# A change to a kernel

A Trainium2 kernel in raw Bass. Each change is traced through the code before it is run; then its result is given, and at the end why.

## The inputs

From the reference program:

~~~python
kernel_name = 'mk_hybrid_d2_jaxref_r4_56f1ab'
~~~

The reference program's inputs, by name, type and shape:

~~~text
L0_attn_a_x: float32 [1, 4096, 256]
L0_attn_a_W_qkv: float32 [768, 256]
L0_attn_a_W_o: float32 [256, 256]
L0_attn_b_W_Q: float32 [256, 256]
L0_attn_b_W_K: float32 [256, 256]
L0_attn_b_W_V: float32 [256, 256]
L0_attn_b_W_O: float32 [256, 256]
L0_ffn_W_exp: float32 [256, 1024]
L0_ffn_b_exp: float32 [1024]
L0_ffn_up_weights: float32 [10, 512, 2, 2]
L0_ffn_up_bias: float32 [1024]
L0_ffn_down_weights: float32 [10, 512, 2, 2]
L0_ffn_W_con: float32 [1024, 256]
L0_ffn_b_con: float32 [256]
L0_ffn_down_bias: float32 [256]
L1_attn_a_Wq: float32 [256, 1024]
L1_attn_a_Wk: float32 [256, 1024]
L1_attn_a_Wv: float32 [256, 1024]
L1_attn_a_Wo: float32 [1024, 256]
L1_attn_a_bo: float32 [256]
L1_attn_b_Wq: float32 [256, 256]
L1_attn_b_bq: float32 [256]
L1_attn_b_Wdown: float32 [256, 64]
L1_attn_b_bdown: float32 [64]
L1_attn_b_Wup: float32 [64, 512]
L1_attn_b_bup: float32 [512]
L1_attn_b_Wout: float32 [256, 256]
L1_attn_b_bout: float32 [256]
L1_ffn_w_gate: int32 [768, 256]
L1_ffn_w_up: int32 [768, 256]
L1_ffn_w_down: int32 [256, 768]
~~~

## The kernel

This version passes the check below. Parts that the changes do not touch are left out, as marked.

~~~python
from contextlib import ExitStack
import concourse.bass as bass
from concourse import mybir
F32 = mybir.dt.float32
BF16 = mybir.dt.bfloat16
I32 = mybir.dt.int32
ACT = mybir.ActivationFunctionType
ALU = mybir.AluOpType
AX = mybir.AxisListType
P = 128
BANK = 512
S = 4096
D = 256
# ... lines 14 to 17 left out
CHUNK = 512
TPC = CHUNK // P
CHUNKS = S // CHUNK
# ... lines 21 to 25 left out
DMA = 16
class Head:
    def __init__(self, turn, r):
        self.turn, self.r = turn, r
    def at(self, per_head, c):
        return self.turn * (3 * per_head) + (self.r * per_head + c)
    def past(self, per_head, c):
        return self.at(per_head, c + 1)
# ... lines 34 to 38 left out
    def index(self):
# ... lines 40 to 49 left out
def begin_at_one(sp, *semaphores):
    for s in semaphores:
        sp.sem_inc(s, 1)
# ... lines 53 to 65 left out
def attention(nc, sem, tag, q_parts, k_parts, v_cols_dram, heads_out, consts, beside=None):
# ... lines 67 to 71 left out
    work = [sum(job[2] for job in jobs[:j + 1]) for j in range(len(jobs))]
# ... lines 73 to 76 left out
    with ExitStack() as ctx:
# ... lines 78 to 107 left out
        def _(sp):
            def load(h):
                q, k, n, full = q_rows[:, h.slot, :], k_rows[:, h.slot, :], h.index, loaded[h.slot]
                sp.dma_start(q[0:3 * HD], q_parts[n]).then_inc(full, DMA)
                sp.dma_start(k[0:3 * HD], k_parts[n][0].partition_broadcast(3)).then_inc(full, DMA)
                sp.dma_start(q[3 * HD:5 * HD], q_parts[n][0:2]).then_inc(full, DMA)
                sp.dma_start(k[3 * HD:5 * HD], k_parts[n][1].partition_broadcast(2)).then_inc(full, DMA)
                sp.dma_start(q[5 * HD:6 * HD], q_parts[n][0]).then_inc(full, DMA)
                sp.dma_start(k[5 * HD:6 * HD], k_parts[n][2]).then_inc(full, DMA)
                sp.dma_start(v_cols[:, h.slot], v_cols_dram[n]).then_inc(full, DMA)
# ... lines 118 to 122 left out
            def store_out(h, s):
                sp.wait_ge(acc_read, h.at(2, s + 3))
                for c in range(4):
                    q0, row = (4 * s + c) * BANK, 32 * (3 - c if s else c)
                    sp.dma_start(heads_out[h.index][:, q0:q0 + BANK],
                                 out_t[row:row + HD + 1, s, :]).then_inc(out_stored[s], DMA)
            def step(h, loads, last):
                if loads:
                    sp.wait_ge(pv_done, h.at(T, NE))
                    load(h.next(2))
# ... lines 133 to 137 left out
            begin_at_one(sp, first_read, shift_stored, *out_stored)
            load(Head(0, 0))
            load(Head(0, 1))
# ... lines 141 to 226 left out
        def _(act):
            def exponentials(h, g):
# ... lines 229 to 233 left out
            def step(h, last):
                for g in range(R):
                    if g + 1 < R:
                        exponentials(h, g + 1)
                    elif not last:
                        exponentials(h.next(1), 0)
                    if g in COPIES:
                        copy_out(h, g)
            def copy_out(h, g):
                s = COPIES.index(g)
                act.wait_ge(out_stored[s], h.past(4 * DMA, 0))
                act.wait_ge(pv_done, h.at(T, NE + 4 * g + 4))
                nc.scalar.copy(out_t[:, s, :], acc_ps[:, s, :]).then_inc(acc_read, 1)
            act.sem_inc(exp_ready, NS)
            act.sem_inc(pv_done, NE)
            exponentials(Head(0, 0), 0)
# ... lines 250 to 282 left out
class Chunk:
    def __init__(self, turn, parity):
        self.turn, self.r = turn, parity
    def at(self, per_chunk, c):
        return self.turn * (2 * per_chunk) + (self.r * per_chunk + c)
    def past(self, per_chunk, c):
        return self.at(per_chunk, c + 1)
    def next(self):
        return Chunk(self.turn, self.r + 1)
    @property
    def index(self):
        return self.turn * 2 + self.r
    @property
    def parity(self):
        return self.r % 2
def each_chunk(eng, ahead, work, before=None):
    def step(n):
        if before:
            before(n.next())
        work(n, lambda: ahead(n.next()))
    if before:
        before(Chunk(0, 0))
    ahead(Chunk(0, 0))
    with eng.Fori(0, CHUNKS // 2 - 1) as turn:
        for r in range(2):
            step(Chunk(turn, r))
    step(Chunk(CHUNKS // 2 - 1, 0))
    work(Chunk(CHUNKS // 2 - 1, 1), nothing)
def two_ahead(eng, load, work):
    load(Chunk(0, 0))
# ... lines 313 to 322 stand in the diff
        self.nc, self.ctx, self.tag, self.new_sem = nc, ctx, tag, sem
    def sb(self, name, shape, dt=F32):
        return self.ctx.enter_context(self.nc.sbuf_tensor(f"{self.tag}_{name}", shape, dt))
    def ps(self, name, shape):
        return self.ctx.enter_context(self.nc.psum_tensor(f"{self.tag}_{name}", shape, F32))
    def sem(self, name):
        return self.new_sem(f"{self.tag}_{name}")
def by_chunk(x):
    return x.rearrange("(n t p) d -> n p t d", t=TPC, p=P)
class Normed:
    def __init__(self, st, x, ident):
        self.st, self.nc, self.x, self.ident = st, st.nc, by_chunk(x), ident
        self.raw = st.sb("raw", [P, 2, TPC, D])
        self.normed = st.sb("normed", [P, TPC, D])
        self.stats = st.sb("stats", [P, TPC, 6])
        self.moments = st.sb("moments", [P, TPC, 2])
        self.variance = st.sb("variance", [P, TPC])
        self.inverse = st.sb("inverse", [P, TPC])
        self.power_of = st.sb("power_of", [P, TPC])
        self.xt = st.sb("xt", [P, 2, DK, CHUNK])
        self.turned_ps = st.ps("turned_ps", [P, DK, CHUNK])
        self.x_loaded = [st.sem("x_loaded0"), st.sem("x_loaded1")]
        self.stats_ready = st.sem("stats_ready")
        self.passed = st.sem("passed")
        self.moments_ready = st.sem("moments_ready")
        self.variance_ready = st.sem("variance_ready")
        self.inverse_ready = st.sem("inverse_ready")
        self.normed_ready = st.sem("normed_ready")
        self.turned_ready = st.sem("turned_ready")
        self.xt_ready = st.sem("xt_ready")
        self.from_one = (self.normed_ready, self.turned_ready, self.xt_ready)
    def load(self, sp, n):
        sp.dma_start(self.raw[:, n.parity], self.x[n.index]).then_inc(self.x_loaded[n.parity], DMA)
# ... lines 356 to 362 left out
    def normalise(self, dve, n):
        self.measure(dve, n)
        self.apply(dve, n)
    def measure(self, dve, n):
        raw = self.raw[:, n.parity]
        dve.wait_ge(self.x_loaded[n.parity], n.turn * DMA + (n.r // 2 + 1) * DMA)
        for t in range(TPC):
            self.nc.vector.bn_stats(self.stats[:, t, :], raw[:, t, :]).then_inc(self.stats_ready, 1)
# ... lines 371 to 377 left out
    def apply(self, dve, n):
        raw = self.raw[:, n.parity]
        dve.wait_ge(self.inverse_ready, n.at(1, 2))
        dve.wait_ge(self.turned_ready, n.past(DK, 0))
        for t in range(TPC):
            self.nc.vector.tensor_scalar(self.normed[:, t, :], raw[:, t, :], self.moments[:, t, 0:1],
                                         self.inverse[:, t:t + 1], ALU.subtract, ALU.mult).then_inc(self.normed_ready, 1)
    def turn(self, pe, n):
        pe.wait_ge(self.normed_ready, n.past(TPC, TPC))
        pe.wait_ge(self.xt_ready, n.past(DK, 0))
        for k in range(DK):
            for t in range(TPC):
                done = pe.transpose(self.turned_ps[:, k, t * P:(t + 1) * P], self.normed[:, t, k * P:(k + 1) * P],
                                    self.ident[:, :])
            done.then_inc(self.turned_ready, 1)
    def copy(self, act, n):
        for k in range(DK):
            act.wait_ge(self.turned_ready, n.past(DK, k + 1))
            self.nc.scalar.copy(self.xt[:, n.parity, k, :], self.turned_ps[:, k, :]).then_inc(self.xt_ready, 1)
def turn_weights(nc, sem, tag, ident, matrices):
# ... lines 398 to 404 left out
    with ExitStack() as ctx:
        st = Stage(nc, sem, ctx, tag)
        N = 4
        raw = [st.sb(f"raw{i}", [P, D]) for i in range(N)]
# ... lines 409 to 417 left out
        def _(sp):
            for i, (src, _, factor) in enumerate(pieces):
                if i >= N:
                    sp.wait_ge(turned_ready, i - N + 1)
                sp.dma_start((raw if factor is None else raw_int)[i % N][:, :], src).then_inc(piece_loaded[i % N], DMA)
        @block.vector
        def _(dve):
            for i, (_, _, factor) in enumerate(pieces):
                if factor is not None:
# ... lines 427 to 429 left out
                    nc.vector.tensor_scalar(raw[i % N][:, :], raw_int[i % N][:, :], factor, None,
                                            ALU.mult).then_inc(dequantised, 1)
        @block.tensor
        def _(pe):
            for i, (_, _, factor) in enumerate(pieces):
# ... lines 435 to 440 left out
                for k in range(DK):
                    done = pe.transpose(turned_ps[:, i % N, k * P:(k + 1) * P], raw[i % N][:, k * P:(k + 1) * P],
# ... lines 443 to 445 left out
        def _(act):
            for i, (_, dst, _) in enumerate(pieces):
# ... lines 448 to 450 left out
                nc.scalar.copy(turned[:, i % N].rearrange("p k r -> p (k r)"),
# ... lines 452 to 460 left out
def project(nc, sem, tag, x, ident, q_parts, k_parts, v_cols_dram, weights, rotary=None):
    with ExitStack() as ctx:
        st = Stage(nc, sem, ctx, tag)
        front = Normed(st, x, ident)
# ... lines 465 to 493 left out
        def _(sp):
            begin_at_one(sp, v_stored, *parts_stored, *cut_done, *front.from_one)
            for w, src in zip((wq, wk, wv), weights):
                sp.dma_start(w[:, :, :], src.rearrange("(k p) n -> p k n", p=P)).then_inc(w_loaded, DMA)
            def ahead(n, first=False):
                sp.wait_ge(front.normed_ready, n.past(TPC, 0))
                front.load(sp, n)
                if partner_w:
                    if not first:
                        sp.wait_ge(pair_read, n.at(4, -2))
                    for i in range(2):
                        sp.dma_start(cos_sin[:, n.parity, i, :], rotary[i].rearrange("p (n s) -> n p s", s=CHUNK)[n.index]
                                     ).then_inc(table_loaded[n.parity], DMA)
            def work(n, ahead_next):
                ahead_next()
                sp.wait_ge(v_read, n.at(2, 4))
                sp.dma_start(v_cols_dram.rearrange("h p (n t) c -> n p h (t c)", t=TPC)[n.index],
                             v_tiles[:, :, :, :].rearrange("p h t c -> p h (t c)")).then_inc(v_stored, DMA)
                for u, (kind, m) in enumerate(UNITS):
                    b = u % 2
                    sp.wait_ge(cut_done[b], n.past(2, u // 2 + 1))
                    sp.sem_inc(passed[2], 1)
                    dst = (q_parts, k_parts)[kind].rearrange("a (m p) (n s) -> n m p a s", p=P, s=CHUNK)[n.index][m]
                    sp.dma_start(dst, parts[:, b]).then_inc(parts_stored[b], DMA)
            ahead(Chunk(0, 0), True)
            with sp.Fori(0, CHUNKS // 2 - 1) as turn:
                for r in range(2):
                    work(Chunk(turn, r), lambda: ahead(Chunk(turn, r + 1)))
            work(Chunk(CHUNKS // 2 - 1, 0), lambda: ahead(Chunk(CHUNKS // 2 - 1, 1)))
            work(Chunk(CHUNKS // 2 - 1, 1), nothing)
            sp.wait_ge(v_stored, 1 + CHUNKS * DMA)
            for b in range(2):
                sp.wait_ge(parts_stored[b], 1 + CHUNKS * 2 * DMA)
# ... lines 527 to 553 left out
            def work(n, ahead_next):
                ahead_next()
                cut(pool, n, 1)
                cut(pool, n, 3)
# ... lines 558 to 563 left out
            def work(n, ahead_next):
                xt = front.xt[:, n.parity]
                pe.wait_ge(front.xt_ready, n.past(DK, DK))
                for i in range(2):
                    pe.wait_ge(v_read, n.at(2, i + 1))
                    for j in range(2):
                        t = 2 * i + j
                        for k in range(DK):
                            done = pe.matmul(v_ps[:, i, j * D:(j + 1) * D], xt[:, k, t * P:(t + 1) * P], wv[:, k, :],
                                             start=k == 0, stop=k == DK - 1)
                    done.then_inc(v_ready, 1)
                for u in range(4):
                    if u == 3:
                        ahead_next()
                    pair(n, u, xt)
# ... lines 579 to 589 left out
        def _(act):
# ... lines 591 to 593 left out
            def work(n, ahead_next):
                act.wait_ge(v_stored, n.past(DMA, 0))
                for i in range(2):
                    act.wait_ge(v_ready, n.at(2, i + 1))
                    nc.scalar.copy(v_tiles[:, :, 2 * i:2 * i + 2, 0:HD].rearrange("p h t c -> p t h c"),
                                   v_ps[:, i, :].rearrange("p (t h c) -> p t h c", t=2, h=H)).then_inc(v_read, 1)
                if not partner_w:
                    for u in range(4):
                        b = u % 2
                        if u == 3:
                            ahead_next()
                        act.wait_ge(pair_ready, n.at(4, u + 1))
                        act.wait_ge(cut_done[b], n.past(2, u // 2))
                        nc.scalar.copy(value[:, b], pair_ps[:, b, 0, :]).then_inc(pair_read, 1)
                else:
                    ahead_next()
            each_chunk(act, lambda n: front.copy(act, n), work)
# ... lines 611 to 617 left out
            def work(n, ahead_next):
                for u, (kind, m) in enumerate(UNITS):
                    b = u % 2
                    if partner_w:
                        dve.wait_ge(pair_ready, n.at(4, u + 1))
                        dve.wait_ge(cut_done[b], n.past(2, u // 2))
                        if u == 0:
                            dve.wait_ge(table_loaded[n.parity], n.turn * 2 * DMA + (n.r // 2 + 1) * 2 * DMA)
                        for i, rot in enumerate((rot_a, rot_b)):
                            table = cos_sin[:, n.parity, i, :]
                            done = nc.vector.tensor_tensor(rot[:, b], pair_ps[:, b, i, :], table, ALU.mult)
                        done.then_inc(pair_read, 1)
                    if u == 2:
                        ahead_next()
                    if b == 0:
                        cut(dve, n, u)
            dve.wait_ge(v_tiles_set, 2)
            each_chunk(dve, lambda n: front.apply(dve, n), work, before=lambda n: front.measure(dve, n))
def merge_heads(nc, sem, tag, x, x_out, heads_out, w_out):
    with ExitStack() as ctx:
        st = Stage(nc, sem, ctx, tag)
        w = st.sb("w", [P, DK, D])
        spread = st.sb("spread", [H, DK, P])
        raw = st.sb("raw", [P, 2, TPC, D])
# ... lines 642 to 647 left out
        y_ps = st.ps("y_ps", [P, 2, BANK])
# ... lines 649 to 652 left out
        y_stored = [st.sem("y_stored0"), st.sem("y_stored1")]
# ... lines 654 to 656 left out
        def _(sp):
            begin_at_one(sp, scaled_ready, spread_ready, y_added, *y_stored)
            sp.dma_start(w[:, :, :], w_out.rearrange("(k p) n -> p k n", p=P)).then_inc(w_loaded, DMA)
            def load(n):
                full = loaded[n.parity]
                sp.dma_start(raw[:, n.parity], by_chunk(x)[n.index]).then_inc(full, DMA)
                cut = heads_out.rearrange("h r (n s) -> n h r s", s=CHUNK)[n.index]
                for m in range(DK):
                    sp.dma_start(rows[:, n.parity, m, :], cut[m * H // 2:(m + 1) * H // 2, 0:HD, :]).then_inc(full, DMA)
                sp.dma_start(sums[:, n.parity, :], cut[:, HD, :]).then_inc(full, DMA)
            def work(n, load_later):
                sp.wait_ge(y_added, n.past(2, 2))
                sp.dma_start(by_chunk(x_out)[n.index], y[:, n.parity]).then_inc(y_stored[n.parity], DMA)
                load_later()
            two_ahead(sp, load, work)
            for b in range(2):
                sp.wait_ge(y_stored[b], 1 + CHUNKS // 2 * DMA)
# ... lines 674 to 685 left out
        def _(pe):
# ... lines 687 to 694 left out
            def work(n, ahead_next):
                pe.wait_ge(scaled_ready, n.past(DK, DK))
                pe.wait_ge(y_added, n.past(2, 0))
                for i in range(2):
                    if i == 1:
                        ahead_next()
                    for j in range(2):
                        t = 2 * i + j
                        for m in range(DK):
                            done = pe.matmul(y_ps[:, i, j * D:(j + 1) * D], scaled[:, n.parity, m, t * P:(t + 1) * P],
                                             w[:, m, :], start=m == 0, stop=m == DK - 1)
                    done.then_inc(y_ready, 1)
            each_chunk(pe, ahead, work)
        @block.vector
        def _(dve):
# ... lines 710 to 717 left out
            def work(n, ahead_next):
                ahead_next()
                dve.wait_ge(y_stored[n.parity], 1 + n.turn * DMA + n.r // 2 * DMA)
                for i in range(2):
                    dve.wait_ge(y_ready, n.at(2, i + 1))
                    nc.vector.tensor_tensor(y[:, n.parity, 2 * i:2 * i + 2, :].rearrange("p t d -> p (t d)"), y_ps[:, i, :],
                                            raw[:, n.parity, 2 * i:2 * i + 2, :].rearrange("p t d -> p (t d)"),
                                            ALU.add).then_inc(y_added, 1)
            each_chunk(dve, ahead, work)
def feed_forward(nc, sem, tag, x, x_out, ident, hidden, w_in, w_gate, w_down, in_bias=None, out_biases=()):
    M = hidden // P
    gated = w_gate is not None
    with ExitStack() as ctx:
        st = Stage(nc, sem, ctx, tag)
        front = Normed(st, x, ident)
# ... lines 733 to 742 left out
        y_ps = st.ps("y_ps", [P, 2, BANK])
# ... lines 744 to 748 left out
        y_stored = [st.sem("y_stored0"), st.sem("y_stored1")]
# ... lines 750 to 760 left out
        def _(sp):
            begin_at_one(sp, y_added, *y_stored, *front.from_one)
# ... lines 763 to 765 left out
            def work(n, load_later):
                sp.wait_ge(y_added, n.past(2, 2))
                sp.dma_start(by_chunk(x_out)[n.index], y[:, n.parity]).then_inc(y_stored[n.parity], DMA)
                load_later()
            two_ahead(sp, lambda n: front.load(sp, n), work)
            for b in range(2):
                sp.wait_ge(y_stored[b], 1 + CHUNKS // 2 * DMA)
        @block.gpsimd
        def _(pool):
# ... lines 775 to 779 left out
            def work(n, ahead_next):
                ahead_next()
                if out_biases:
                    pool.wait_ge(front.normed_ready, n.past(TPC, TPC))
                    flat_x = front.raw[:, n.parity].rearrange("p (i t) d -> p i (t d)", i=2)
                    for i in range(2):
                        pool.tensor_tensor(flat_x[:, i, :], flat_x[:, i, :], bias_out[:, 0, :], ALU.add).then_inc(biased, 1)
                        pool.wait_ge(biased, n.at(2, i + 1))
            each_chunk(pool, lambda n: front.power(pool, n), work)
        @block.tensor
        def _(pe):
            pe.wait_ge(w_loaded, W_LOADS)
            def work(n, ahead_next):
# ... lines 793 to 803 left out
                for i in range(2):
                    for j in range(2):
                        t = 2 * i + j
                        for m in range(M):
                            if i == 0 and j == 0:
                                pe.wait_ge(act_ready, n.at(M, m + 3))
                            done = pe.matmul(y_ps[:, i, j * D:(j + 1) * D], act_t[:, m, t * P:(t + 1) * P], wd[:, m, :],
# ... lines 811 to 814 left out
        def _(act):
            act.wait_ge(w_loaded, W_LOADS)
            act.sem_inc(act_ready, 2)
            def work(n, ahead_next):
                for m in range(M):
                    act.wait_ge(up_ready, n.at(M, m + 1))
                    if gated:
                        act.wait_ge(act_ready, n.at(M, m + 1))
                        nc.scalar.activation(silu_t[:, m % 2, :], up_ps[:, m % 2, 0, :], ACT.Silu).then_inc(silu_ready, 1)
                    else:
                        nc.scalar.activation(act_t[:, m, :], up_ps[:, m % 2, 0, :], ACT.Gelu,
                                             bias=bias_in[:, m:m + 1]).then_inc(act_ready, 1)
                ahead_next()
            each_chunk(act, lambda n: front.copy(act, n), work)
        @block.vector
        def _(dve):
            def work(n, ahead_next):
                for m in range(M if gated else 0):
                    if m == M - 2:
                        ahead_next()
                    dve.wait_ge(silu_ready, n.at(M, m + 1))
                    nc.vector.tensor_tensor(act_t[:, m, :], up_ps[:, m % 2, 1, :], silu_t[:, m % 2, :],
                                            ALU.mult).then_inc(act_ready, 1)
                if not gated:
                    ahead_next()
                if out_biases:
                    dve.wait_ge(biased, n.at(2, 2))
                dve.wait_ge(y_stored[n.parity], 1 + n.turn * DMA + n.r // 2 * DMA)
                for i in range(2):
                    dve.wait_ge(y_ready, n.at(2, i + 1))
                    nc.vector.tensor_tensor(y[:, n.parity, 2 * i:2 * i + 2, :].rearrange("p t d -> p (t d)"), y_ps[:, i, :],
                                            front.raw[:, n.parity, 2 * i:2 * i + 2, :].rearrange("p t d -> p (t d)"),
                                            ALU.add).then_inc(y_added, 1)
            each_chunk(dve, lambda n: front.normalise(dve, n), work)
# ... lines 849 to 853 left out
def linear_state(nc, sem, tag, x, ident, w_k, w_v, state_out):
    with ExitStack() as ctx:
        st = Stage(nc, sem, ctx, tag)
        front = Normed(st, x, ident)
# ... lines 858 to 877 left out
        def _(sp):
            begin_at_one(sp, state_added, *front.from_one)
            sp.dma_start(wk[:, :, :], w_k.rearrange("(k p) n -> p k n", p=P)).then_inc(w_loaded, DMA)
            sp.dma_start(wv[:, :, :], w_v.rearrange("(k p) n -> p k n", p=P)).then_inc(w_loaded, DMA)
            def ahead(n):
                sp.wait_ge(front.normed_ready, n.past(TPC, 0))
                front.load(sp, n)
# ... lines 885 to 934 left out
        def _(act):
# ... lines 936 to 938 left out
            def work(n, ahead_next):
                for t in range(TPC):
                    for f in range(HALVES):
                        act.wait_ge(low_ready, n.at(TPC * HALVES, HALVES * t + f + 1))
                        nc.scalar.activation(low[:, f, :], low[:, f, :], ACT.Exp).then_inc(exp_ready, 1)
                    act.wait_ge(products, n.at(TPC, t + 1))
                    for f in range(HALVES):
                        act.wait_ge(v_ready, n.at(TPC * HALVES, HALVES * t + f + 1))
                        nc.scalar.copy(v_ones[:, t % 2, f * HL // 2:(f + 1) * HL // 2, 0:EL],
                                       v_ps[:, :].rearrange("p (h c) -> p h c", c=EL)).then_inc(v_copied, 1)
                ahead_next()
            each_chunk(act, lambda n: front.copy(act, n), work)
        @block.vector
        def _(dve):
# ... lines 953 to 974 left out
            each_chunk(dve, lambda n: front.normalise(dve, n), work)
            dve.wait_ge(state_added, 1 + CHUNKS * 3)
# ... lines 977 to 982 left out
def linear_output(nc, sem, tag, x, x_out, ident, w_q, state_in, w_out, bias):
    with ExitStack() as ctx:
        st = Stage(nc, sem, ctx, tag)
        front = Normed(st, x, ident)
# ... lines 987 to 998 left out
        y_ps = st.ps("y_ps", [P, 2, BANK])
# ... lines 1000 to 1005 left out
        y_stored = [st.sem("y_stored0"), st.sem("y_stored1")]
# ... lines 1007 to 1009 left out
        def _(sp):
            begin_at_one(sp, z_copied, out_ready, top_ready, y_added, *y_stored, *front.from_one)
# ... lines 1012 to 1016 left out
            def work(n, load_later):
                sp.wait_ge(y_added, n.past(2, 2))
                sp.dma_start(by_chunk(x_out)[n.index], y[:, n.parity]).then_inc(y_stored[n.parity], DMA)
                load_later()
            two_ahead(sp, lambda n: front.load(sp, n), work)
            for b in range(2):
                sp.wait_ge(y_stored[b], 1 + CHUNKS // 2 * DMA)
        @block.gpsimd
        def _(pool):
# ... lines 1026 to 1029 left out
            def work(n, ahead_next):
                ahead_next()
                pool.wait_ge(front.normed_ready, n.past(TPC, TPC))
                flat_x = front.raw[:, n.parity].rearrange("p (i t) d -> p i (t d)", i=2)
                for i in range(2):
                    pool.tensor_tensor(flat_x[:, i, :], flat_x[:, i, :], bias_all[:, :], ALU.add).then_inc(biased, 1)
                    pool.wait_ge(biased, n.at(2, i + 1))
            each_chunk(pool, lambda n: front.power(pool, n), work)
        @block.tensor
        def _(pe):
# ... lines 1040 to 1046 left out
            def work(n, ahead_next):
# ... lines 1048 to 1060 left out
                for i in range(2):
                    for j in range(2):
                        t = 2 * i + j
                        for a in range(PAIRS):
                            if i == 0 and j == 0:
                                pe.wait_ge(out_ready, n.past(PAIRS, a + 1))
                            done = pe.matmul(y_ps[:, i, j * D:(j + 1) * D], outs[:, a, t * P:(t + 1) * P], wo[:, a, :],
# ... lines 1068 to 1071 left out
        def _(act):
            act.wait_ge(eps_set, 1)
            def work(n, ahead_next):
                def exp(a):
                    act.wait_ge(low_ready, n.at(PAIRS, a + 1))
                    nc.scalar.activation(low[:, a % 2, :], low[:, a % 2, :], ACT.Exp).then_inc(exp_ready, 1)
                exp(0)
                for a in range(PAIRS):
                    if a + 1 < PAIRS:
                        exp(a + 1)
                    act.wait_ge(z_ready, n.at(PAIRS, a + 1))
                    if a > 1:
                        act.wait_ge(out_ready, n.past(PAIRS, a - 1))
                    nc.scalar.activation(z[:, a % 2, :], z_ps[:, :], ACT.Identity, bias=eps[:, 0:1]).then_inc(z_copied, 1)
                ahead_next()
            each_chunk(act, lambda n: front.copy(act, n), work)
        @block.vector
        def _(dve):
            dve.sem_inc(phi_ready, 2)
            def work(n, ahead_next):
# ... lines 1092 to 1115 left out
                dve.wait_ge(y_stored[n.parity], 1 + n.turn * DMA + n.r // 2 * DMA)
                for i in range(2):
                    dve.wait_ge(y_ready, n.at(2, i + 1))
                    nc.vector.tensor_tensor(y[:, n.parity, 2 * i:2 * i + 2, :].rearrange("p t d -> p (t d)"), y_ps[:, i, :],
                                            front.raw[:, n.parity, 2 * i:2 * i + 2, :].rearrange("p t d -> p (t d)"),
                                            ALU.add).then_inc(y_added, 1)
            each_chunk(dve, lambda n: front.normalise(dve, n), work)
# ... lines 1123 to 1125 left out
class Tile:
    def __init__(self, turn, r):
        self.turn, self.r = turn, r
# ... lines 1129 to 1136 left out
    def chunk(self):
        return Chunk(self.turn, self.r // TPC)
def each_tile(eng, steps, ahead):
    def body(turn, r, present=lambda r: True):
        for lag, step in steps:
            if present(r - lag):
                step(Tile(turn, r - lag))
    ahead(Chunk(0, 0))
    for r in range(TPC):
        if r == TPC - 1:
            ahead(Chunk(0, 1))
        body(0, r, lambda r: r >= 0)
    with eng.Fori(0, CHUNKS // 2 - 1) as turn:
        for r in range(TPC, TPC + TURN):
            if r % TPC == TPC - 1:
                ahead(Chunk(turn, r // TPC + 1))
            body(turn, r)
    for r in range(TPC, TURN + max(lag for lag, _ in steps)):
        body(CHUNKS // 2 - 1, r, lambda r: r < TURN)
def attention_over_heads(nc, sem, tag, x, x_out, ident, weights, rotary):
    Wq, bq, Wdown, bdown, Wup, bup, Wout, bout = weights
    with ExitStack() as ctx:
        st = Stage(nc, sem, ctx, tag)
        front = Normed(st, x, ident)
# ... lines 1161 to 1164 left out
        b_down = st.sb("b_down", [LATENT, 1])
        cos_sin = st.sb("cos_sin", [P, 2, TILES, HD])
        latent = st.sb("latent", [LATENT + 1, 2, CHUNK])
        rot_a, rot_b = st.sb("rot_a", [P, 2 * D]), st.sb("rot_b", [P, 2 * D])
        qk = st.sb("qk", [P, 2, 2 * D])
        v_t = st.sb("v_t", [P, 2, H, HD])
        score_terms = st.sb("score_terms", [P, 2, H, H, HD])
        scores = st.sb("scores", [P, 2, H, H])
        exps = st.sb("exps", [P, 2, H, H])
        probs = st.sb("probs", [P, 2, H, H])
        out_terms = st.sb("out_terms", [P, 2, H, H, HD])
        row_max, row_sum = st.sb("row_max", [P, H]), st.sb("row_sum", [P, H])
        over = st.sb("over", [P, H])
        attended_t = st.sb("attended_t", [P, 2, DK, P])
        y = st.sb("y", [P, 2, TPC, D])
        qk_ps = st.ps("qk_ps", [P, 2, BANK])
        v_ps, latent_ps = st.ps("v_ps", [P, D]), st.ps("latent_ps", [LATENT, CHUNK])
        back_ps, y_ps = st.ps("back_ps", [P, DK, P]), st.ps("y_ps", [P, D])
        w_loaded, ones_set = st.sem("w_loaded"), st.sem("ones_set")
        latent_ready, latent_read = st.sem("latent_ready"), st.sem("latent_read")
        qk_ready, v_ready, v_copied = st.sem("qk_ready"), st.sem("v_ready"), st.sem("v_copied")
        products_made = st.sem("products_made")
        qk_rotated = st.sem("qk_rotated")
        terms_made, scores_made = st.sem("terms_made"), st.sem("scores_made")
        max_made, shifted, exp_made = st.sem("max_made"), st.sem("shifted"), st.sem("exp_made")
        sum_made, over_made = st.sem("sum_made"), st.sem("over_made")
        probs_made = st.sem("probs_made")
# ... lines 1192 to 1197 stand in the diff
                 (b_down[:, :], bdown.rearrange("(p o) -> p o", o=1)),
                 (b_rows[:, 0, :], bq.rearrange("(o n) -> o n", o=1)), (b_rows[:, 1, :], bout.rearrange("(o n) -> o n", o=1)),
                 (cos_sin[:, 0], rotary[0]), (cos_sin[:, 1], rotary[1])]
        for i in range(2):
            loads.append((w_up[0:LATENT, i, :].rearrange("p (h c) -> p h c", c=HD),
                          Wup.rearrange("p (h two c) -> two p h c", two=2, c=HD)[i]))
            loads.append((w_up[LATENT:LATENT + 1, i, :].rearrange("p (h c) -> p h c", c=HD),
                          bup.rearrange("(o h two c) -> two o h c", o=1, two=2, c=HD)[i]))
        W_LOADS = len(loads) * DMA
# ... lines 1207 to 1222 stand in the diff
            eng.wait_ge(v_copied, i.at(3))
            eng.wait_ge(back_ready, i.at(1))
            p = probs[:, i.slot, :, heads].rearrange("p h (g o) -> p g h o", o=1).broadcast_to(shape)
            v = v_t[:, i.slot, heads, :].rearrange("p g (o d) -> p g o d", o=1).broadcast_to(shape)
            eng.tensor_tensor(out_terms[:, i.slot, heads], p, v, ALU.mult).then_inc(out_terms_made[half], 1)
        @block.gpsimd
        def _(pool):
            front.start_power(pool)
            pool.memset(ones[:, :], 1.0).then_inc(ones_set, 1)
            pool.wait_ge(ones_set, 1)
            pool.memset(latent[LATENT:LATENT + 1, :, :], 1.0).then_inc(ones_set, 1)
            pool.wait_ge(ones_set, 2)
            pool.sem_inc(terms_made, 2)
            pool.sem_inc(out_terms_made[1], 2)
            def multiply_qk(i):
                pool.wait_ge(qk_rotated, i.at(3))
                pool.wait_ge(scores_made, i.at(1))
                q = qk[:, i.slot, 0:D].rearrange("p (h o d) -> p h o d", o=1, d=HD).broadcast_to([P, H, H, HD])
                k = qk[:, i.slot, D:2 * D].rearrange("p (o g d) -> p o g d", o=1, d=HD).broadcast_to([P, H, H, HD])
                pool.tensor_tensor(score_terms[:, i.slot], q, k, ALU.mult).then_inc(terms_made, 1)
                pool.wait_ge(terms_made, i.at(3))
            def multiply_v(i):
                pool.wait_ge(probs_made, i.at(3))
                multiply(pool, i, 1)
                pool.wait_ge(out_terms_made[1], i.at(3))
            each_tile(pool, [(0, multiply_qk), (2, multiply_v)], lambda n: front.power(pool, n))
        @block.tensor
        def _(pe):
# ... lines 1251 to 1253 left out
            def make_latent(n):
                pe.wait_ge(front.xt_ready, n.past(DK, DK))
                pe.wait_ge(latent_read, n.past(1, 0))
# ... lines 1257 to 1259 left out
                done.then_inc(latent_ready, 1)
            def project_tile(i):
                n, tokens = i.chunk, slice(i.r % TPC * P, (i.r % TPC + 1) * P)
                if i.r % TPC == 0:
                    make_latent(n)
                pe.wait_ge(qk_rotated, i.at(1))
                for k in range(DK):
                    pe.matmul(qk_ps[:, i.slot, 0:D], front.xt[:, n.parity, k, tokens], wq[:, k, :], start=k == 0, stop=False)
                pe.matmul(qk_ps[:, i.slot, 0:D], ones[:, :], b_rows[:, 0, :], start=False, stop=True)
                pe.wait_ge(latent_read, n.past(1, 1))
                pe.matmul(qk_ps[:, i.slot, D:2 * D], latent[:, n.parity, tokens], w_up[:, 0, :],
                          start=True, stop=True).then_inc(qk_ready, 1)
                pe.wait_ge(v_copied, i.at(2))
                pe.matmul(v_ps[:, :], latent[:, n.parity, tokens], w_up[:, 1, :],
                          start=True, stop=True).then_inc(v_ready, 1)
            def turn_back(i):
                pe.wait_ge(out_terms_made[0], i.at(1))
                pe.wait_ge(out_terms_made[1], i.at(3))
                pe.wait_ge(back_copied, i.at(2))
                for k in range(DK):
                    for g in range(H):
                        done = pe.matmul(back_ps[:, k, :], out_terms[:, i.slot, g, k * H // 2:(k + 1) * H // 2, :]
                                         .rearrange("p h d -> p (h d)"), ident[:, :], start=g == 0, stop=g == H - 1)
                done.then_inc(back_ready, 1)
            def project_out(i):
                pe.wait_ge(back_copied, i.at(3))
                pe.wait_ge(y_added, i.at(2))
# ... lines 1287 to 1293 stand in the diff
            act.sem_inc(v_copied, 2)
            act.sem_inc(back_copied, 2)
            def copy_latent(n):
                act.wait_ge(latent_ready, n.at(1, 1))
                nc.scalar.activation(latent[0:LATENT, n.parity, :], latent_ps[:, :], ACT.Identity,
                                     bias=b_down[:, 0:1]).then_inc(latent_read, 1)
            def copy_v(i):
                if i.r % TPC == 0:
                    copy_latent(i.chunk)
                act.wait_ge(v_ready, i.at(1))
                act.wait_ge(back_ready, i.at(1))
                nc.scalar.copy(v_t[:, i.slot, :, :].rearrange("p g d -> p (g d)"), v_ps[:, :]).then_inc(v_copied, 1)
            def exponentials(i):
                act.wait_ge(shifted, i.at(1))
                act.wait_ge(probs_made, i.at(1))
                nc.scalar.activation(exps[:, i.slot, :, :], scores[:, i.slot, :, :], ACT.Exp,
                                     scale=HD ** -0.5).then_inc(exp_made, 1)
# ... lines 1311 to 1317 stand in the diff
            dve.sem_inc(qk_rotated, 2)
            dve.sem_inc(scores_made, 2)
            dve.sem_inc(probs_made, 2)
            dve.sem_inc(y_added, 2)
            def rotate(i):
                def halves(t):
                    return t.rearrange("p (h two j) -> p h two j", two=2, j=HD // 2)
                dve.wait_ge(qk_ready, i.at(1))
                dve.wait_ge(qk_rotated, i.at(2))
                both = qk_ps[:, i.slot, :]
                tile = bass.ds(i.turn * TURN + i.r, 1)
                nc.vector.tensor_tensor(rot_a[:, :].rearrange("p (h d) -> p h d", d=HD),
                                        both.rearrange("p (h d) -> p h d", d=HD),
                                        cos_sin[:, 0, tile, :].broadcast_to([P, 2 * H, HD]),
                                        ALU.mult).then_inc(products_made, 1)
                for half in range(2):
                    nc.vector.tensor_tensor(halves(rot_b[:, :])[:, :, half, :], halves(both)[:, :, 1 - half, :],
                                            cos_sin[:, 1, tile, half * HD // 2:(half + 1) * HD // 2]
                                            .broadcast_to([P, 2 * H, HD // 2]),
                                            ALU.mult).then_inc(products_made, 1)
                dve.wait_ge(products_made, i.steps(3, 3))
                dve.wait_ge(terms_made, i.at(1))
                nc.vector.tensor_tensor(qk[:, i.slot, :], rot_a[:, :], rot_b[:, :], ALU.add).then_inc(qk_rotated, 1)
            def shift_scores(i):
                dve.wait_ge(terms_made, i.at(3))
                nc.vector.tensor_reduce(scores[:, i.slot, :, :], score_terms[:, i.slot], AX.X, ALU.add).then_inc(scores_made, 1)
                dve.wait_ge(scores_made, i.at(3))
                nc.vector.tensor_reduce(row_max[:, :], scores[:, i.slot, :, :], AX.X, ALU.max).then_inc(max_made, 1)
                dve.wait_ge(max_made, i.at(1))
                nc.vector.tensor_tensor(scores[:, i.slot, :, :], scores[:, i.slot, :, :],
                                        row_max[:, :].rearrange("p (h o) -> p h o", o=1).broadcast_to([P, H, H]),
                                        ALU.subtract).then_inc(shifted, 1)
            def attend(i):
                dve.wait_ge(exp_made, i.at(1))
                nc.vector.tensor_reduce(row_sum[:, :], exps[:, i.slot, :, :], AX.X, ALU.add).then_inc(sum_made, 1)
                dve.wait_ge(sum_made, i.at(1))
                nc.vector.reciprocal(over[:, :], row_sum[:, :]).then_inc(over_made, 1)
                dve.wait_ge(over_made, i.at(1))
                dve.wait_ge(back_ready, i.at(1))
                nc.vector.tensor_tensor(probs[:, i.slot, :, :], exps[:, i.slot, :, :],
                                        over[:, :].rearrange("p (h o) -> p h o", o=1).broadcast_to([P, H, H]),
                                        ALU.mult).then_inc(probs_made, 1)
                dve.wait_ge(probs_made, i.at(3))
                multiply(dve, i, 0)
            def add_y(i):
# ... lines 1363 to 1372 stand in the diff
    W = 2 * PAIRS_BF
    st = Stage(nc, sem, ctx, "fold")
    rows = [st.sb("rows0", [P, DK, W]), st.sb("rows1", [P, DK, W])]
    line = [st.sb("line0", [1, W]), st.sb("line1", [1, W])]
    product, line_product = st.sb("product", [P, DK, PAIRS_BF]), st.sb("line_product", [1, PAIRS_BF])
    pair_w = [st.sb("pair_w0", [P, PAIRS_BF, 2, 2]), st.sb("pair_w1", [P, PAIRS_BF, 2, 2])]
    last_bias = st.sb("last_bias", [1, W])
    rows_loaded, line_loaded, *pair_loaded, stored = dma_sems
    step = st.sem("step")
    def program(pool):
        done = [0]
        def chained(ins):
            done[0] += 1
            ins.then_inc(step, 1)
            pool.wait_ge(step, done[0])
        def load_pairs(n):
            weights = up_weights[n] if n < BF_STAGES else down_weights[2 * BF_STAGES - 1 - n]
            pool.dma_start(pair_w[n % 2][:, :, :, :].rearrange("p k i j -> p (k i j)"),
                           weights.rearrange("k i j -> (k i j)").partition_broadcast(P)).then_inc(pair_loaded[n % 2], DMA)
        def stage(src, dst, tmp, weights, stride, transposed, count):
            halves = [t.rearrange("p (n two s) -> p n two s", two=2, s=stride) for t in (src, dst)]
            t = tmp.rearrange("p (n s) -> p n s", s=stride)
            w = weights.rearrange("p (n s) i j -> p n s i j", s=stride)
            for i in range(2):
                for j in range(2):
                    wij = w[:, :, :, j, i] if transposed else w[:, :, :, i, j]
                    out = t if j else halves[1][:, :, i, :]
# ... lines 1400 to 1433 left out
        def sem(name):
            used.append(ctx.enter_context(nc.semaphore(name)))
            return used[-1]
# ... lines 1437 to 1540 left out
~~~

## The check

Each version is built for the chip and then run in the instruction-level simulator with its race detector on. The run must end, and the outputs must be finite and agree with the reference within bounds. A version can fail by a data race, a semaphore race, a deadlock, NaN or inf, wrong values, a read of memory that it has not written, or a refusal by the build. The simulator fills memory that was never written with NaN and refuses most reads of bytes that still belong to an earlier tile.

## Change 1, to the kernel above

~~~diff
--- before.py
+++ after.py
@@ -313,10 +313,10 @@
     load(Chunk(0, 1))
     with eng.Fori(0, CHUNKS // 2 - 1) as turn:
         for r in range(2):
-            work(Chunk(turn, r), lambda n=Chunk(turn, r + 2): load(n))
+            work(Chunk(turn, r), lambda n=Chunk(turn, r + 2), **what: load(n, **what))
     for r in range(2):
         work(Chunk(CHUNKS // 2 - 1, r), nothing)
-def nothing(*_):
+def nothing(*_, **__):
     pass
 class Stage:
     def __init__(self, nc, sem, ctx, tag):
@@ -1192,6 +1192,7 @@
         out_terms_made = [st.sem("out_terms_made0"), st.sem("out_terms_made1")]
         back_ready, back_copied = st.sem("back_ready"), st.sem("back_copied")
         y_ready, y_added = st.sem("y_ready"), st.sem("y_added")
+        x_in_y = [st.sem("x_in_y0"), st.sem("x_in_y1")]
         y_stored = [st.sem("y_stored0"), st.sem("y_stored1")]
         loads = [(wq[:, :, :], Wq.rearrange("(k p) n -> p k n", p=P)), (w_out[:, :, :], Wout.rearrange("(k p) n -> p k n", p=P)),
                  (w_down[:, :, :], Wdown.rearrange("(k p) n -> p k n", p=P)),
@@ -1207,16 +1208,24 @@
         block = ctx.enter_context(nc.Block())
         @block.sync
         def _(sp):
-            begin_at_one(sp, latent_read, *y_stored, *front.from_one)
+            begin_at_one(sp, latent_read, *front.from_one)
             for dst, src in loads:
                 sp.dma_start(dst, src).then_inc(w_loaded, DMA)
+            def load(n, normed=True, residual=True):
+                if normed:
+                    front.load(sp, n)
+                if residual:
+                    sp.dma_start(y[:, n.parity], by_chunk(x)[n.index]).then_inc(x_in_y[n.parity], DMA)
             def work(n, load_later):
+                sp.wait_ge(front.normed_ready, n.past(TPC, TPC))
+                load_later(residual=False)
                 sp.wait_ge(y_added, n.at(TPC, TPC + 2))
                 sp.dma_start(by_chunk(x_out)[n.index], y[:, n.parity]).then_inc(y_stored[n.parity], DMA)
-                load_later()
-            two_ahead(sp, lambda n: front.load(sp, n), work)
+                sp.wait_ge(y_stored[n.parity], n.turn * DMA + (n.r // 2 + 1) * DMA)
+                load_later(normed=False)
+            two_ahead(sp, load, work)
             for b in range(2):
-                sp.wait_ge(y_stored[b], 1 + CHUNKS // 2 * DMA)
+                sp.wait_ge(y_stored[b], CHUNKS // 2 * DMA)
         def multiply(eng, i, half):
             heads = (slice(0, SHARE), slice(SHARE, H))[half]
             shape = [P, heads.stop - heads.start, H, HD]
@@ -1287,7 +1296,7 @@
                 for k in range(DK):
                     pe.matmul(y_ps[:, :], attended_t[:, i.slot, k, :], w_out[:, k, :], start=k == 0, stop=False)
                 pe.matmul(y_ps[:, :], ones[:, :], b_rows[:, 1, :], start=False, stop=True).then_inc(y_ready, 1)
-            each_tile(pe, [(0, project_tile), (3, project_out), (2, turn_back)], lambda n: front.turn(pe, n))
+            each_tile(pe, [(0, project_tile), (4, project_out), (3, turn_back)], lambda n: front.turn(pe, n))
         @block.scalar
         def _(act):
             act.wait_ge(w_loaded, W_LOADS)
@@ -1311,7 +1320,7 @@
             def copy_back(i):
                 act.wait_ge(back_ready, i.at(3))
                 nc.scalar.copy(attended_t[:, i.slot, :, :], back_ps[:, :, :]).then_inc(back_copied, 1)
-            each_tile(act, [(0, copy_v), (1, exponentials), (2, copy_back)], lambda n: front.copy(act, n))
+            each_tile(act, [(0, copy_v), (1, exponentials), (3, copy_back)], lambda n: front.copy(act, n))
         @block.vector
         def _(dve):
             dve.wait_ge(w_loaded, W_LOADS)
@@ -1363,10 +1372,10 @@
                 n, t = i.chunk, i.r % TPC
                 dve.wait_ge(y_ready, i.at(1))
                 if t == 0:
-                    dve.wait_ge(y_stored[n.parity], 1 + n.turn * DMA + n.r // 2 * DMA)
-                nc.vector.tensor_tensor(y[:, n.parity, t, :], y_ps[:, :], front.raw[:, n.parity, t, :],
+                    dve.wait_ge(x_in_y[n.parity], n.turn * DMA + (n.r // 2 + 1) * DMA)
+                nc.vector.tensor_tensor(y[:, n.parity, t, :], y_ps[:, :], y[:, n.parity, t, :],
                                         ALU.add).then_inc(y_added, 1)
-            each_tile(dve, [(0, rotate), (3, add_y), (1, shift_scores), (2, attend)], lambda n: front.normalise(dve, n))
+            each_tile(dve, [(0, rotate), (4, add_y), (2, attend), (1, shift_scores)], lambda n: front.normalise(dve, n))
 BF_STAGES, PAIRS_BF = 10, 512
 def fold_butterflies(nc, sem, ctx, w_exp, b_exp, up_weights, up_bias, w_con_turned, down_weights,
                      dma_sems, w_up_out, bias_out, w_down_out):
~~~

### Trace

**Step 1. Hunks in order.**
- `two_ahead`: the deferred load takes keywords. `nothing` accepts them too.
- New semaphores `x_in_y[0..1]` in `attention_over_heads`.
- `block.sync`: `y_stored` no longer begins at one. `load` has a `front.raw` part and a `y` part. `work` reloads raw early, stores `y`, waits for that store, then reloads x into `y`. The final wait drops its 1.
- PE: `project_out` lag 3→4, `turn_back` lag 2→3.
- Scalar: `copy_back` lag 2→3.
- Vector: `add_y` adds in place on `y` and waits on `x_in_y`. Its lag goes 3→4, and `attend` now precedes `shift_scores`.

**Step 2. Do the keywords reach every caller?** `load_later(residual=False)` goes through `lambda n=Chunk(turn, r + 2), **what: load(n, **what)`, with n taken from the default. On the last two chunks `nothing(residual=False)` is accepted by `**__`. The other users of `two_ahead` call `load_later()` with nothing, so `what` is empty. No fault here.

**Step 3. Can the early raw reload overwrite data still being read?** For chunk 0, SP waits `normed_ready >= n.past(TPC, TPC)`, which is 0 + 5. The semaphore begins at 1, so four `tensor_scalar` completions are needed. These are the last readers of raw for that chunk in the printed code: `bn_stats` precedes them through the `inverse_ready` chain (its middle lines are left out), and `add_y` now reads `y`. The load of chunk 2 then raises `x_loaded[0]` from 16 to 32, which matches `n.turn * DMA + (n.r // 2 + 1) * DMA` with turn 1, r 0. The reload is ordered.

**Step 4. Residual path in `y`.** The first loads put x chunks 0 and 1 into `y[:, 0]` and `y[:, 1]`, with `x_in_y` at 16 each. `add_y` at t = 0 of chunk 0 waits 0 + 16, and chunk 2 (turn 1, r 0) waits 32. The store waits `y_added >= n.at(TPC, TPC + 2)`, which is 6 for chunk 0: start 2 plus four adds. `sp.wait_ge(y_stored[n.parity], ...)` wants 16 for chunk 0, exactly one store with a start of zero. Only after that full count does the reload write `y`. The Trainium skill's DMA page says the full increment of 16 means the data has landed, so store and reload are ordered. Total per parity: four stores, 64, equal to `CHUNKS // 2 * DMA`. The in-place add has one PSUM tensor input, `y_ps`, and one SBUF input, which is legal on VectorE.

**Step 5. Semaphore conventions needed for the lags.** `Tile.at` is in left-out lines, but its use fixes it as tile number plus constant: `qk_ready` at `i.at(1)` is "tile i made" from a start of 0, and `qk_rotated`, with a printed `sem_inc(..., 2)`, is awaited at `i.at(3)` for "tile i made". `v_copied` has the printed `act.sem_inc(v_copied, 2)`. The start of `back_ready` is in unprinted lines 1251–1253. `turn_back` adds one per tile, and `copy_back` waits `back_ready, i.at(3)` before reading the `back_ps` of tile i. For the last tile, 31, that is 34 against 32 increments, so a start of at least 2 is needed. A start above 2 would let `copy_back` pass before its own tile was turned. The start is therefore 2.

**Step 6. Does `copy_v` still meet `turn_back` in time?** `copy_v(i)` holds two waits: `act.wait_ge(v_ready, i.at(1))` and `act.wait_ge(back_ready, i.at(1))`. With start 2, the second means `turn_back(i - 2)` is complete (the guard on the `v_t` slot). For i = 0 and 1 the values are 1 and 2, met by the start. For i = 2 the value is 3, so `turn_back(0)` must complete.

On PE, the step list is `[(0, project_tile), (4, project_out), (3, turn_back)]`. `each_tile` runs body r as `project_tile(r)`, `project_out(r-4)`, `turn_back(r-3)`, leaving out negatives in the prologue. Thus `turn_back(0)` is issued in body 3, after `project_tile(3)`.

Within `project_tile(3)`, the line `pe.wait_ge(v_copied, i.at(2))` wants 5. Start 2 plus three copies: `copy_v(0)`, `copy_v(1)` and `copy_v(2)` must all be done. This guards the single `v_ps`.

Question: can `copy_v(2)` finish first? It needs `back_ready >= 3`, given only by `turn_back(0)`, which stands behind the wait on `v_copied >= 5` in the PE stream. PE waits for the Scalar engine, and the Scalar engine waits for PE. No other printed line raises `back_ready` or `v_copied`.

**Step 7. Same walk with the old lag, as a check of the counting.** With lag 2, PE body 2 ran `project_tile(2)` and then `turn_back(0)`. `project_tile(2)` wants `v_copied >= 4`, two copies, free of any `turn_back`. `turn_back(0)` needs `out_terms` of tile 0, from `attend(0)` on Vector and `multiply_v(0)` on Pool, both at lag 2, whose chains reach back to tile 0 only. It then raised `back_ready` to 3, `copy_v(2)` went on, and `project_tile(3)` found 5. The old order was live. Moving `turn_back` one body later, past `project_tile(3)`, is exactly what closes the cycle.

**Step 8. Could hardware or another queue break it?** The wait sits in the PE instruction stream before `turn_back`'s matmuls. The Trainium skill's TensorE page allows only LDWEIGHTS to be pulled ahead; matmuls stay in program order. `done.then_inc(back_ready, 1)` rides on the last matmul of `turn_back(0)`, so it cannot come early. On the Scalar engine, `copy_v(2)` is in body 2 ahead of everything later, and strict FIFO keeps it there.

**Step 9. Remaining places, briefly.** `attend(2)` waits for `back_ready >= 3` in Vector body 4, after PE body 3, which adds no cycle of its own. `exponentials(r-1)` wants `probs_made` of tile r-3, made in Vector body r-1: live. `attend` before `shift_scores` is live too, since `exp_made` for tile r-2 follows `shifted` of body r-1. For the epilogue, each engine drains to its own largest lag, 11 for PE and Vector. The semaphore total with two more names cannot be formed from the printed lines.

**Step 10. Weighing.** The residual move through `y` is ordered throughout and no race was found in it. The cycle of Step 6 arises in the prologue, at tile 3, on every schedule, before any output of this stage is stored. The forecast is a hang, with PE at `v_copied >= 5` and the Scalar engine at `back_ready >= 3`.

Verdict before the run: it deadlocks (chance of passing: 3 in 100).

### Result

The version deadlocked.

~~~text
DeadlockException: Deadlock detected!
simulate(): machine quiescent with 12 timeline(s) still parked — deadlock:
  Core 0: ACT waits for PE, PE waits for ACT.
  The program has branches, so an instruction said to be still to come may never run.
  Core 0: ACT is stuck at I-31523 (TensorCopy, kernel.py:1314): a3_back_ready (Sem209) is 2 and must be >= 3. PE I-30718 (Matmult, kernel.py:1290) would add 1, but comes 33 instructions after I-30683, where PE is stuck; 15 more instructions would add to it.
  Core 0: PE is stuck at I-30683 (Matmult, kernel.py:1282): a3_v_copied (Sem222) is 4 and must be >= 5. ACT I-31523 (TensorCopy, kernel.py:1314) would add 1, but ACT is stuck at it; 13 more instructions would add to it.
  Core 0: DVE is stuck at I-31802 (TensorReduce, kernel.py:1361): a3_exp_made (Sem215) is 1 and must be >= 2. ACT I-31526 (Activation, kernel.py:1318) would add 1, but comes 2 instructions after I-31523, where ACT is stuck; 14 more instructions would add to it.
  Core 0: PL is stuck at I-30459 (EventSemaphore, just before kernel.py:1236): a3_probs_made (Sem212) is 3 and must be >= 4. DVE I-31807 (TensorTensor, kernel.py:1366) would add 1, bu
~~~

## Trying a fix

Step 6 found it: ACT holds `copy_v(2)` at `a3_back_ready` 2 of 3, PE holds `project_tile(3)` at `a3_v_copied` 4 of 5. The `v_t` slot needs only both `multiply` halves finished, so `copy_v` should wait on `out_terms_made`, not on the delayed `turn_back`.

~~~diff
--- before.py
+++ after.py
@@ -1283,5 +1283,5 @@
                           start=True, stop=True).then_inc(v_ready, 1)
             def turn_back(i):
-                pe.wait_ge(out_terms_made[0], i.at(1))
+                pe.wait_ge(out_terms_made[0], i.at(3))
                 pe.wait_ge(out_terms_made[1], i.at(3))
                 pe.wait_ge(back_copied, i.at(2))
@@ -1311,5 +1311,6 @@
                     copy_latent(i.chunk)
                 act.wait_ge(v_ready, i.at(1))
-                act.wait_ge(back_ready, i.at(1))
+                act.wait_ge(out_terms_made[0], i.at(1))
+                act.wait_ge(out_terms_made[1], i.at(1))
                 nc.scalar.copy(v_t[:, i.slot, :, :].rearrange("p g d -> p (g d)"), v_ps[:, :]).then_inc(v_copied, 1)
             def exponentials(i):
@@ -1329,4 +1330,5 @@
             dve.sem_inc(probs_made, 2)
             dve.sem_inc(y_added, 2)
+            dve.sem_inc(out_terms_made[0], 2)
             def rotate(i):
                 def halves(t):
~~~

Both halves of `out_terms_made` now begin at 2, so `i.at(1)` means that tile i - 2 has been multiplied, the last use of the `v_t` slot. For `copy_v(2)` that work is in Vector and Pool body 2, ahead of `project_tile(3)`. The later lags then run without a cycle. `attended_t`, `probs` and `out_terms` keep their guards. The remaining risk is a race in the residual path that the hang hid, or a left-out use of these semaphores. Chance of passing: 86 in 100.

The patched version passed the check.

The pass confirms that waiting on `out_terms_made` breaks the cycle, and the check found no race or later deadlock; the patched version was not run on a chip. It cures the fault and gives up nothing: every lag and the residual path of the change stay. The start of 2 and both thresholds were tested only together. The meaning of `i.at` rests on left-out lines. The waits on `back_ready` in `attend` and `multiply` need no change.

## Why change 1 failed

The rule comes from the code: a wait stops its engine's stream, so the instruction that meets it must not stand behind a wait that depends on it. Before the change, lag 2 put `turn_back(0)` ahead of `project_tile(3)` and protected these lines. The waits on DVE and Pool follow from the cycle. A chip would hang too, since the code makes both engines wait on these semaphores.

The trace in hindsight. Step 6 decided it: its values and engines are the message's, and the thresholds printed there fit its tiles. Step 7 is false at "whose chains reach back to tile 0 only". Vector and Pool run in order, so before `attend(0)` and `multiply_v(0)` in body 2 they also pass `rotate` and `multiply_qk` of tiles 1 and 2. The old order is still live, because `project_tile(2)` stands ahead of `turn_back(0)` on PE, and its waits reach only `rotate(0)`, the latent copy and `copy_v(1)`, none of which needs `turn_back(0)`. Step 5 inferred the start of `back_ready` from use, its lines being left out; the printed value of 2 confirms it. It likewise inferred `Tile.at`, and the printed thresholds fit. Step 3 takes chunk 2 as turn 1, r 0, but `each_tile` hands it to `normalise` as `Chunk(0, 2)`; the threshold is 32 either way. Step 9's drain to 11 rests on the unprinted value of `TURN`. The trace named no second fault, and the patched version keeps the `y` reload it cleared, with all the new lags.

To carry over. When a pipeline step is given a larger lag, list each engine's waits in body order for the first tiles. Check that no wait that stands ahead of the moved step on its own engine depends on that step, directly or through another engine. Where one does, see whether a wait in that chain can wait on the event that it really needs.
